# A change to a kernel

A Trainium2 kernel in raw Bass. Each change is traced through the code before it is run; then its result is given, and at the end why.

## The inputs

From the reference program:

~~~python
kernel_name = 'mk_dlrm_tower_d1_rec_r8_a82cc0'
~~~

The reference program's inputs, by name, type and shape:

~~~text
r_dense_features: float32 [2048, 128]
ids: int32 [2048, 26]
tbl_0: float32 [1000, 128]
tbl_1: float32 [1000, 128]
tbl_2: float32 [12500, 128]
tbl_3: float32 [1250, 128]
tbl_4: float32 [125000, 128]
tbl_5: float32 [1250, 128]
tbl_6: float32 [1250, 128]
tbl_7: float32 [1000, 128]
tbl_8: float32 [12500, 128]
tbl_9: float32 [1000, 128]
tbl_10: float32 [12500, 128]
tbl_11: float32 [1000, 128]
tbl_12: float32 [12500, 128]
tbl_13: float32 [1000, 128]
tbl_14: float32 [1000, 128]
tbl_15: float32 [12500, 128]
tbl_16: float32 [1000, 128]
tbl_17: float32 [12500, 128]
tbl_18: float32 [1000, 128]
tbl_19: float32 [1000, 128]
tbl_20: float32 [12500, 128]
tbl_21: float32 [1250, 128]
tbl_22: float32 [12500, 128]
tbl_23: float32 [1000, 128]
tbl_24: float32 [1000, 128]
tbl_25: float32 [1000, 128]
W_top1: float32 [607, 512]
b_top1: float32 [512]
W_top2: float32 [512, 256]
b_top2: float32 [256]
W_top3: float32 [256, 1]
~~~

## The kernel

This version passes the check below.

~~~python
from contextlib import ExitStack
import concourse.bass as bass
from concourse import mybir
F32 = mybir.dt.float32
F32R = mybir.dt.float32r
I32 = mybir.dt.int32
U32 = mybir.dt.uint32
ALU = mybir.AluOpType
ACT = mybir.ActivationFunctionType
P = 128
BATCH = 2048
D = 128
NF = 26
GROUP = 256
NGROUP = BATCH // GROUP
TILES = GROUP // P
NJ, NP = 4, 64
NQ = NP // TILES
SLOTS = 32
VOCAB = [1000, 1000, 12500, 1250, 125000, 1250, 1250, 1000, 12500, 1000, 12500, 1000, 12500,
         1000, 1000, 12500, 1000, 12500, 1000, 1000, 12500, 1250, 12500, 1000, 1000, 1000]
NX = 6
SMALL = 1000
VC = 8
VP = SMALL // VC
PICKED = [f for f in range(NF) if VOCAB[f] == SMALL][:NX]
GATHERED = [f for f in range(NF) if f not in PICKED]
NG = len(GATHERED)
ORDER = GATHERED + PICKED
NPAIR = NF * (NF + 1) // 2
PCH = [(c, min(P, NPAIR - c)) for c in range(0, NPAIR, P)]
OFF = [s * NF - s * (s - 1) // 2 for s in range(NF)]
H1, H2 = 512, 256
M1, M2 = H1 // P, H2 // P
RING = 3
STAGE = 3
HALF = (NX + 1) // 2
TRUNS = [(s, min(4, NG + 1 - s)) for s in range(0, NG + 1, 4)]
TUNITS = [(t, s, n) for t in range(TILES) for s, n in TRUNS]
GUNITS = NP // 4
GTUNITS = [list(range(f, min(f + 4, NF))) for f in range(0, NF, 4)]
PICK_UNITS = [list(range(k, min(k + 2, NX))) for k in range(0, NX, 2)]
FILL = {"G": [0], "GT": [1, 2], "ZT": [3], "L1": [4], "L2": [5], "L3": []}
LATE = 5
MIDDLE = 2
E0, E1, G0, G1, T0, T1, H0, H1B = range(8)
BANK = {("T", u): (E0, E1, T0, T1)[u % 4] for u in range(len(TUNITS))}
BANK |= {("G", u): (G0, G1, H0, H1B)[u % 4] for u in range(GUNITS)}
BANK |= {("GT", u): (T0, T1, G0, G1)[u % 4] for u in range(len(GTUNITS))}
BANK |= {("ZT", 0): G1, ("ZT", 1): T0, ("L1", 0): H0, ("L1", 1): H1B, ("L2", 0): H0, ("L2", 1): H1B, ("L3", 0): H0}
BANK |= {("PICK", u): (E0, E1)[u % 2] for u in range(len(PICK_UNITS))}
USES = list(BANK)
AHEAD = (GUNITS // TILES - 2, GUNITS // TILES - 2)
BEFORE = {use: sum(BANK[o] == BANK[use] for o in USES[:n]) for n, use in enumerate(USES)}
PER_GROUP = [sum(BANK[o] == b for o in USES) for b in range(8)]
EARLY = [sum(BANK[o] == b for o in USES if o[0] == "PICK") for b in range(8)]
FULL_PER_GROUP = [n - early for n, early in zip(PER_GROUP, EARLY)]
def build(nc, dense, idx, rows, gathered_tables, picked_tables, w1p, w1a, w1b, b1, w2, b2, w3,
          ident_in, vid_in, y):
    with ExitStack() as ctx:
        def sb(name, shape, dt=F32):
            return ctx.enter_context(nc.sbuf_tensor(name, shape, dt))
        def sem(name):
            return ctx.enter_context(nc.semaphore(name))
        idx_sb = [sb(f"idx{h}", [P, TILES, NG], U32) for h in (0, 1)]
        dense_sb = [sb(f"dense{h}", [P, TILES, D]) for h in (0, 1)]
        rows_sb = [sb(f"rows{q}", [P, HALF, GROUP], I32) for q in (0, 1)]
        E = sb("E", [P, 2 * TILES, NG, D])
        ET = sb("ET", [P, NP, NJ, SLOTS])
        shared = sb("shared", [P, max(STAGE * VC * D, NP * NF + BATCH)])
        raw = shared[:, 0:STAGE * VC * D].rearrange("p (n m) -> p n m", n=STAGE)
        G = shared[:, 0:NP * NF].rearrange("q (p f) -> q p f", p=NP)
        Z = shared[0:NP, NP * NF:NP * NF + NJ * NPAIR].rearrange("p (j m) -> p j m", j=NJ)
        y_row = shared[NP:NP + 1, NP * NF:NP * NF + BATCH]
        table_hi = sb("table_hi", [P, NX, VC * D], F32R)
        table_lo = sb("table_lo", [P, NX, VC * D], F32R)
        onehot = sb("onehot", [P, RING, VC, GROUP], F32R)
        zT_hi = sb("zT_hi", [P, len(PCH), GROUP], F32R)
        zT_lo = sb("zT_lo", [P, len(PCH), GROUP], F32R)
        xT_hi = sb("xT_hi", [P, GROUP], F32R)
        xT_lo = sb("xT_lo", [P, GROUP], F32R)
        h1T = sb("h1T", [P, M1, GROUP])
        h2T = sb("h2T", [P, M2, GROUP])
        ident = sb("ident", [P, P])
        vid = sb("vid", [P, VC])
        w1p_hi = sb("w1p_hi", [P, len(PCH), H1], F32R)
        w1p_lo = sb("w1p_lo", [P, len(PCH), H1], F32R)
        w1d_hi = sb("w1d_hi", [P, H1], F32R)
        w1d_lo = sb("w1d_lo", [P, H1], F32R)
        w1_raw = E[:, 2 * TILES - 1, :, :].rearrange("p a b -> p (a b)")
        w1p_raw = w1_raw[:, 0:len(PCH) * H1].rearrange("p (c m) -> p c m", c=len(PCH))
        w1a_raw = w1_raw[:, 3 * H1:4 * H1]
        w1b_raw = w1_raw[:, 4 * H1:5 * H1]
        w2_sb = sb("w2_sb", [P, M1, H2])
        w3_sb = sb("w3_sb", [P, M2])
        b1_sb = sb("b1_sb", [P, M1])
        b2_sb = sb("b2_sb", [P, M2])
        bank = [ctx.enter_context(nc.psum_tensor(f"bank_{n}", [P, 512], F32))
                for n in ("E0", "E1", "G0", "G1", "T0", "T1", "H0", "H1")]
        consts_loaded = sem("consts_loaded")
        weights_loaded = sem("weights_loaded")
        w1_loaded = sem("w1_loaded")
        idx_loaded = [sem(f"idx_loaded{h}") for h in (0, 1)]
        dense_loaded = [sem(f"dense_loaded{h}") for h in (0, 1)]
        rows_loaded = [sem(f"rows_loaded{q}") for q in (0, 1)]
        raw_loaded = [sem(f"raw_loaded{n}") for n in range(STAGE)]
        gathered = [[sem(f"gathered{n}_{k}") for k in range(len(TRUNS))] for n in range(2 * TILES)]
        hi_ready = sem("hi_ready")
        lo_ready = sem("lo_ready")
        w1d_sum = sem("w1d_sum")
        w1_hi_ready = sem("w1_hi_ready")
        w1_ready = sem("w1_ready")
        z_hi_ready = sem("z_hi_ready")
        x_lo_ready = sem("x_lo_ready")
        onehot_ready = sem("onehot_ready")
        onehot_used = sem("onehot_used")
        bank_full = [sem(f"bank_full{b}") for b in range(8)]
        bank_empty = [sem(f"bank_empty{b}") for b in range(8)]
        pe_turns = sem("pe_turns")
        pool_turns = sem("pool_turns")
        y_ready = sem("y_ready")
        y_stored = sem("y_stored")
        block = ctx.enter_context(nc.Block())
        def wait_empty(eng, use, i, h):
            b = BANK[use]
            eng.wait_ge(bank_empty[b], i * (2 * PER_GROUP[b]) + (h * PER_GROUP[b] + EARLY[b] + BEFORE[use] + 1))
        def wait_copied(eng, uses, i, h):
            for use in {BANK[u]: u for u in uses}.values():
                b = BANK[use]
                eng.wait_ge(bank_empty[b], i * (2 * PER_GROUP[b]) + (h * PER_GROUP[b] + EARLY[b] + BEFORE[use] + 2))
        def wait_full(eng, use, i, h):
            b = BANK[use]
            n = FULL_PER_GROUP[b]
            eng.wait_ge(bank_full[b], i * (2 * n) + (h * n + BEFORE[use] + 1))
        def picked(i, h, k):
            return i * (2 * NX) + (h * NX + k + 1)
        def group_no(i, h):
            return i * 2 + h
        def et_slots(tile, s, n):
            return ET[:, NQ * tile:NQ * (tile + 1), :, s:s + n].rearrange("d q j f -> d f j q")
        @block.sync
        def _(sync):
            def load_gather_inputs(i, h):
                g = group_no(i, h)
                sync.dma_start(idx_sb[h][:, :, :],
                               idx[bass.ds(g * TILES, TILES), :, :].rearrange("t p f -> p t f")
                               ).then_inc(idx_loaded[h], 16)
                sync.dma_start(dense_sb[h][:, :, :],
                               dense[bass.ds(g * TILES, TILES), :, :].rearrange("t p d -> p t d")
                               ).then_inc(dense_loaded[h], 16)
            def load_rows(i, h, first=False):
                for q in (0, 1):
                    tables = range(q * HALF, min((q + 1) * HALF, NX))
                    if not first:
                        sync.wait_ge(onehot_ready, picked(i, h - 1, tables[-1]))
                    src = rows[:, tables[0]:tables[-1] + 1, bass.ds(group_no(i, h) * GROUP, GROUP)]
                    sync.dma_start(rows_sb[q][:, 0:len(tables), :], src.to_broadcast([P, len(tables), GROUP])
                                   ).then_inc(rows_loaded[q], 16)
            def load_raw(n):
                if n >= STAGE:
                    sync.wait_ge(lo_ready, n - STAGE + 1)
                src = picked_tables[n].rearrange("(p c) d -> p (c d)", c=VC)
                for a, b in ((0, 112), (112, VP)):
                    sync.dma_start(raw[a:b, n % STAGE, :], src[a:b, :]).then_inc(raw_loaded[n % STAGE], 16)
            load_gather_inputs(0, 0)
            load_raw(0)
            load_rows(0, 0, first=True)
            load_raw(1)
            load_raw(2)
            load_gather_inputs(0, 1)
            for n in range(3, NX):
                load_raw(n)
            load_rows(0, 1)
            with sync.Fori(1, NGROUP // 2) as i:
                for h in (0, 1):
                    wait_full(sync, ("T", len(TUNITS) - 1), i - 1, h)
                    load_gather_inputs(i, h)
                    load_rows(i, h)
            sync.wait_ge(y_ready, 1)
            sync.dma_start(y.rearrange("(a s) -> a s", a=1), y_row).then_inc(y_stored, 16)
            sync.wait_ge(y_stored, 16)
        @block.gpsimd
        def _(pool):
            with pool.Fori(0, NGROUP // 2) as i:
                for h in (0, 1):
                    pool.wait_ge(idx_loaded[h], i * 16 + 16)
                    pool.sem_inc(pool_turns, 1)
                    for t in range(TILES):
                        if (h, t) == (1, TILES - 1):
                            pool.wait_ge(w1_ready, 1)
                        for run, (s, n) in enumerate(TRUNS):
                            for table in range(max(s, 1) - 1, s + n - 1):
                                pool.indirect_dma_start(
                                    out=E[:, h * TILES + t, table, :], out_offset=None,
                                    in_=gathered_tables[table],
                                    in_offset=bass.IndirectOffsetOnAxis(ap=idx_sb[h][:, t, table:table + 1], axis=0),
                                ).then_inc(gathered[h * TILES + t][run], 16)
        @block.tensor
        def _(pe):
            def pick(k, i, h, first=False):
                use = ("PICK", k // 2)
                pe.wait_ge(onehot_ready, picked(i, h, k))
                if k % 2 == 0 and not first:
                    wait_empty(pe, use, i, h - 1)
                for c in range(VC):
                    for part in (table_hi, table_lo):
                        last = nc.tensor.matmul(
                            bank[BANK[use]][:, (k % 2) * GROUP:(k % 2 + 1) * GROUP],
                            part[0:VP, k, c * D:(c + 1) * D], onehot[0:VP, k % RING, c, :],
                            start=(c == 0 and part is table_hi), stop=(c == VC - 1 and part is table_lo))
                last.then_inc(onehot_used, 1)
            def fill(stage, i, h, more):
                if more:
                    for k in FILL[stage]:
                        pick(k, i, h + 1)
            def transpose_rows(t, i, h):
                pe.wait_ge(dense_loaded[h], i * 16 + 16)
                for u, (tile, s, n) in enumerate(TUNITS):
                    if tile != t:
                        continue
                    tables = n - (s == 0)
                    pe.wait_ge(gathered[h * TILES + t][s // 4], i * (16 * tables) + 16 * tables)
                    wait_empty(pe, ("T", u), i, h)
                    b = BANK["T", u]
                    for k in range(n):
                        src = dense_sb[h][:, t, :] if s + k == 0 else E[:, h * TILES + t, s + k - 1, :]
                        last = nc.tensor.transpose(bank[b][:, k * P:(k + 1) * P], src, ident[:, :])
                    last.then_inc(bank_full[b], 1)
            def gram(units, i, h):
                for u in units:
                    t, first = divmod(u, GUNITS // TILES)
                    if first == 0:
                        wait_copied(pe, [("T", n) for n, unit in enumerate(TUNITS) if unit[0] == t], i, h)
                    b = BANK["G", u]
                    wait_empty(pe, ("G", u), i, h)
                    for k in range(4):
                        p = 4 * u + k
                        last = nc.tensor.matmul(
                            bank[b][:, k * NJ * NF:(k + 1) * NJ * NF].rearrange("m (j f) -> m j f", j=NJ),
                            ET[:, p, :, :].rearrange("d j s -> d (j s)"), ET[:, p, :, 0:NF],
                            start=True, stop=True)
                    last.then_inc(bank_full[b], 1)
            def group(i, h, more=True):
                transpose_rows(0, i, h)
                gram(range(AHEAD[h]), i, h)
                transpose_rows(1, i, h)
                gram(range(AHEAD[h], GUNITS), i, h)
                fill("G", i, h, more)
                wait_copied(pe, [("G", u) for u in range(GUNITS)], i, h)
                for u, slots in enumerate(GTUNITS):
                    b = BANK["GT", u]
                    wait_empty(pe, ("GT", u), i, h)
                    pe.sem_inc(pe_turns, 1)
                    for k, s in enumerate(slots):
                        last = nc.tensor.transpose(bank[b][0:NP, k * P:(k + 1) * P], G[:, :, s], ident[:, :])
                    last.then_inc(bank_full[b], 1)
                fill("GT", i, h, more)
                wait_copied(pe, [("GT", u) for u in range(len(GTUNITS))], i, h)
                pe.sem_inc(pe_turns, 1)
                for u, chunks in ((0, (0, 1)), (1, (2,))):
                    b = BANK["ZT", u]
                    for c in chunks:
                        c0, n = PCH[c]
                        for j in range(NJ):
                            col = (c - chunks[0]) * GROUP + j * NP
                            last = nc.tensor.transpose(bank[b][0:n, col:col + NP],
                                                       Z[:, j, c0:c0 + n], ident[0:NP, 0:NP])
                    last.then_inc(bank_full[b], 1)
                fill("ZT", i, h, more)
                pe.wait_ge(x_lo_ready, i * 2 + (h + 1))
                wait_copied(pe, [("ZT", 0), ("ZT", 1)], i, h)
                for u in (0, 1):
                    b = BANK["L1", u]
                    for k in (0, 1):
                        m = 2 * u + k
                        out = bank[b][:, k * GROUP:(k + 1) * GROUP]
                        cols = slice(m * P, (m + 1) * P)
                        for n, (w, x) in enumerate(((w1d_hi, xT_hi), (w1d_hi, xT_lo), (w1d_lo, xT_hi))):
                            nc.tensor.matmul(out, w[:, cols], x[:, :], start=(n == 0), stop=False)
                        for c, (c0, n) in enumerate(PCH):
                            for w, z in ((w1p_hi, zT_hi), (w1p_hi, zT_lo), (w1p_lo, zT_hi)):
                                last = nc.tensor.matmul(out, w[0:n, c, cols], z[0:n, c, :], start=False,
                                                        stop=(c == len(PCH) - 1 and w is w1p_lo))
                    last.then_inc(bank_full[b], 1)
                fill("L1", i, h, more)
                wait_copied(pe, [("L1", 0), ("L1", 1)], i, h)
                for u in range(M2):
                    b = BANK["L2", u]
                    for c in range(M1):
                        last = nc.tensor.matmul(bank[b][:, 0:GROUP], w2_sb[:, c, u * P:(u + 1) * P], h1T[:, c, :],
                                                start=(c == 0), stop=(c == M1 - 1))
                    last.then_inc(bank_full[b], 1)
                fill("L2", i, h, more)
                wait_copied(pe, [("L2", 0), ("L2", 1)], i, h)
                b = BANK["L3", 0]
                for c in range(M2):
                    last = nc.tensor.matmul(bank[b][0:1, 0:GROUP], w3_sb[:, c:c + 1], h2T[:, c, :],
                                            start=(c == 0), stop=(c == M2 - 1))
                last.then_inc(bank_full[b], 1)
                fill("L3", i, h, more)
            for k in range(NX):
                pe.wait_ge(lo_ready, k + 1)
                pick(k, 0, 0, first=(k // 2 < 2))
            pe.wait_ge(consts_loaded, 16 * 2)
            pe.wait_ge(weights_loaded, 16 * 4)
            pe.wait_ge(w1_ready, 1)
            with pe.Fori(0, NGROUP // 2 - 1) as i:
                group(i, 0)
                group(i, 1)
            group(NGROUP // 2 - 1, 0)
            group(NGROUP // 2 - 1, 1, more=False)
        @block.scalar
        def _(act):
            def copy_rows(units, i, h):
                for u in units:
                    t, s, n = TUNITS[u]
                    b = BANK["T", u]
                    wait_full(act, ("T", u), i, h)
                    if s == 0:
                        nc.scalar.activation(xT_hi[:, :].rearrange("d (j t q) -> d j t q", j=NJ, t=TILES)[:, :, t, :],
                                             bank[b][:, 0:P].rearrange("d (j q) -> d j q", j=NJ), ACT.Copy)
                    nc.scalar.activation(et_slots(t, s, n),
                                         bank[b][:, 0:n * P].rearrange("d (f j q) -> d f j q", f=n, j=NJ),
                                         ACT.Copy).then_inc(bank_empty[b], 1)
            def copy_picked(unit, i, h):
                ks = PICK_UNITS[unit]
                b = BANK["PICK", unit]
                act.wait_ge(onehot_used, picked(i, h, ks[-1]))
                s, n = NG + 1 + ks[0], len(ks)
                nc.scalar.activation(ET[:, :, :, s:s + n].rearrange("d p j f -> d f j p"),
                                     bank[b][:, 0:n * GROUP].rearrange("d (f j p) -> d f j p", f=n, j=NJ),
                                     ACT.Copy).then_inc(bank_empty[b], 1)
            def fill(stage, i, h, more):
                if more:
                    for unit, ks in enumerate(PICK_UNITS):
                        if ks[-1] in FILL[stage]:
                            copy_picked(unit, i, h + 1)
            def copy_gram(units, i, h):
                for u in units:
                    b = BANK["G", u]
                    wait_full(act, ("G", u), i, h)
                    for j in range(NJ):
                        src = bank[b][32 * j:32 * j + 32, 0:4 * NJ * NF].rearrange("m (k j f) -> m k j f", k=4, j=NJ)
                        last = nc.scalar.activation(G[32 * j:32 * j + 32, 4 * u:4 * u + 4, :], src[:, :, j, :],
                                                    ACT.Copy)
                    last.then_inc(bank_empty[b], 1)
            def group(i, h, more=True):
                even = [u for u in range(len(TUNITS)) if u % 2 == 0]
                copy_rows([u for u in even if TUNITS[u][0] == 0], i, h)
                copy_gram(range(AHEAD[h]), i, h)
                copy_rows([u for u in even if TUNITS[u][0] == 1], i, h)
                copy_gram(range(AHEAD[h], GUNITS), i, h)
                fill("G", i, h, more)
                for u, slots in enumerate(GTUNITS):
                    b = BANK["GT", u]
                    wait_full(act, ("GT", u), i, h)
                    for k, s in enumerate(slots):
                        src = bank[b][0:NP, k * P:(k + 1) * P].rearrange("p (j f) -> p j f", j=NJ)
                        last = nc.scalar.activation(Z[:, :, OFF[s]:OFF[s] + NF - s], src[:, :, s + 1:NF + 1], ACT.Copy)
                    last.then_inc(bank_empty[b], 1)
                fill("GT", i, h, more)
                wait_full(act, ("ZT", 0), i, h)
                nc.scalar.activation(zT_hi[:, 0:2, :], bank[BANK["ZT", 0]][:, :].rearrange("m (c s) -> m c s", c=2),
                                     ACT.Copy).then_inc(z_hi_ready, 1)
                wait_full(act, ("ZT", 1), i, h)
                n = PCH[2][1]
                nc.scalar.activation(zT_hi[0:n, 2, :], bank[BANK["ZT", 1]][0:n, 0:GROUP], ACT.Copy
                                     ).then_inc(z_hi_ready, 1)
                fill("ZT", i, h, more)
                b = BANK["L1", 0]
                wait_full(act, ("L1", 0), i, h)
                for m in (0, 1):
                    last = nc.scalar.activation(h1T[:, m, :], bank[b][:, m * GROUP:(m + 1) * GROUP], ACT.Relu,
                                                bias=b1_sb[:, m:m + 1])
                last.then_inc(bank_empty[b], 1)
                fill("L1", i, h, more)
                b = BANK["L2", 0]
                wait_full(act, ("L2", 0), i, h)
                nc.scalar.activation(h2T[:, 0, :], bank[b][:, 0:GROUP], ACT.Relu,
                                     bias=b2_sb[:, 0:1]).then_inc(bank_empty[b], 1)
                fill("L2", i, h, more)
                b = BANK["L3", 0]
                wait_full(act, ("L3", 0), i, h)
                out = y_row[:, bass.ds(group_no(i, h) * GROUP, GROUP)]
                nc.scalar.activation(out.rearrange("a (t j q) -> a j t q", t=TILES, j=NJ),
                                     bank[b][0:1, 0:GROUP].rearrange("a (j t q) -> a j t q", j=NJ, t=TILES),
                                     ACT.Copy).then_inc(bank_empty[b], 1)
                fill("L3", i, h, more)
            act.dma_start(vid[:, :], vid_in).then_inc(consts_loaded, 16)
            act.dma_start(ident[:, :], ident_in).then_inc(consts_loaded, 16)
            for b in range(8):
                act.sem_inc(bank_empty[b], 1)
            act.dma_start(b1_sb[:, :], b1).then_inc(weights_loaded, 16)
            act.dma_start(b2_sb[:, :], b2).then_inc(weights_loaded, 16)
            act.dma_start(w3_sb[:, :], w3).then_inc(weights_loaded, 16)
            for n in range(NX):
                act.wait_ge(raw_loaded[n % STAGE], 32 * (n // STAGE + 1))
                nc.scalar.activation(table_hi[0:VP, n, :], raw[0:VP, n % STAGE, :], ACT.Copy).then_inc(hi_ready, 1)
                if n == 1:
                    act.dma_start(w1p_raw[:, 0:2, :], w1p[0:2 * P, :].rearrange("(c p) m -> p c m", p=P)
                                  ).then_inc(w1_loaded, 16)
                    act.dma_start(w1p_raw[0:PCH[2][1], 2, :], w1p[2 * P:NPAIR, :]).then_inc(w1_loaded, 16)
                    act.dma_start(w1a_raw, w1a).then_inc(w1_loaded, 16)
                    act.dma_start(w1b_raw, w1b).then_inc(w1_loaded, 16)
                    act.dma_start(w2_sb[:, :, :], w2.rearrange("(c p) m -> p c m", p=P)).then_inc(weights_loaded, 16)
                if n == NX - 2:
                    act.wait_ge(w1_loaded, 16 * 4)
                    nc.scalar.activation(w1p_hi[:, 0:2, :], w1p_raw[:, 0:2, :], ACT.Copy).then_inc(w1_hi_ready, 1)
                    nc.scalar.activation(w1p_hi[0:PCH[2][1], 2, :], w1p_raw[0:PCH[2][1], 2, :], ACT.Copy
                                         ).then_inc(w1_hi_ready, 1)
                    act.wait_ge(w1d_sum, 1)
                    nc.scalar.activation(w1d_hi[:, :], w1a_raw, ACT.Copy).then_inc(w1_hi_ready, 1)
                for unit, ks in enumerate(PICK_UNITS):
                    if ks[-1] == n - 1:
                        copy_picked(unit, 0, 0)
            copy_picked(len(PICK_UNITS) - 1, 0, 0)
            with act.Fori(0, NGROUP // 2 - 1) as i:
                group(i, 0)
                group(i, 1)
            group(NGROUP // 2 - 1, 0)
            group(NGROUP // 2 - 1, 1, more=False)
            wait_copied(act, [("L3", 0)], NGROUP // 2 - 1, 1)
            act.sem_inc(y_ready, 1)
        @block.vector
        def _(dve):
            def make_onehot(k, i, h, first=False):
                q = k // HALF
                if k % HALF == 0:
                    dve.wait_ge(rows_loaded[q], i * 32 + 16 * (h + 1))
                if k >= RING:
                    dve.wait_ge(onehot_used, picked(i, h, k - RING))
                elif not first:
                    dve.wait_ge(onehot_used, picked(i, h - 1, k + RING if k + RING < NX else k))
                for c in range(VC):
                    last = nc.vector.tensor_scalar(onehot[0:VP, k % RING, c, :], rows_sb[q][0:VP, k % HALF, :],
                                                   vid[0:VP, c:c + 1], None, op0=ALU.is_equal)
                last.then_inc(onehot_ready, 1)
            def copy_rows(units, i, h):
                for u in units:
                    t, s, n = TUNITS[u]
                    b = BANK["T", u]
                    wait_full(dve, ("T", u), i, h)
                    if s == 0:
                        nc.vector.tensor_copy(xT_hi[:, :].rearrange("d (j t q) -> d j t q", j=NJ, t=TILES)[:, :, t, :],
                                              bank[b][:, 0:P].rearrange("d (j q) -> d j q", j=NJ))
                    nc.vector.tensor_copy(et_slots(t, s, n),
                                          bank[b][:, 0:n * P].rearrange("d (f j q) -> d f j q", f=n, j=NJ)
                                          ).then_inc(bank_empty[b], 1)
            def group(i, h, more=True):
                copy_rows([u for u in range(len(TUNITS)) if u % 2 and TUNITS[u][0] == 0], i, h)
                if more:
                    for k in range(MIDDLE):
                        make_onehot(k, i, h + 1)
                copy_rows([u for u in range(len(TUNITS)) if u % 2 and TUNITS[u][0] == 1], i, h)
                wait_copied(dve, [("T", u) for u, (_, s, _) in enumerate(TUNITS) if s == 0], i, h)
                nc.vector.tensor_tensor(xT_lo[:, :].rearrange("d (j p) -> d j p", j=NJ),
                                        ET[:, :, :, 0].rearrange("d p j -> d j p"),
                                        xT_hi[:, :].bitcast(F32).rearrange("d (j p) -> d j p", j=NJ),
                                        op=ALU.subtract).then_inc(x_lo_ready, 1)
                if more:
                    for k in range(MIDDLE, LATE):
                        make_onehot(k, i, h + 1)
                for u, (c0, c1, n) in enumerate(((0, 2, P), (2, 3, PCH[2][1]))):
                    b = BANK["ZT", u]
                    dve.wait_ge(z_hi_ready, i * 4 + (2 * h + u + 1))
                    nc.vector.tensor_tensor(zT_lo[0:n, c0:c1, :],
                                            bank[b][0:n, 0:(c1 - c0) * GROUP].rearrange("m (c s) -> m c s", c=c1 - c0),
                                            zT_hi[0:n, c0:c1, :].bitcast(F32),
                                            op=ALU.subtract).then_inc(bank_empty[b], 1)
                if more:
                    for k in range(LATE, NX):
                        make_onehot(k, i, h + 1)
                b = BANK["L1", 1]
                wait_full(dve, ("L1", 1), i, h)
                for m in (2, 3):
                    last = nc.vector.tensor_scalar(h1T[:, m, :], bank[b][:, (m - 2) * GROUP:(m - 1) * GROUP],
                                                   b1_sb[:, m:m + 1], 0.0, op0=ALU.add, op1=ALU.max)
                last.then_inc(bank_empty[b], 1)
                b = BANK["L2", 1]
                wait_full(dve, ("L2", 1), i, h)
                nc.vector.tensor_scalar(h2T[:, 1, :], bank[b][:, 0:GROUP], b2_sb[:, 1:2], 0.0,
                                        op0=ALU.add, op1=ALU.max).then_inc(bank_empty[b], 1)
            nc.vector.memset(ET[:, :, :, NF + 1:SLOTS], 0.0)
            dve.wait_ge(consts_loaded, 32)
            for n in range(NX):
                if n == NX - 1:
                    dve.wait_ge(w1_loaded, 16 * 4)
                    nc.vector.tensor_tensor(w1a_raw, w1a_raw, w1b_raw, op=ALU.add).then_inc(w1d_sum, 1)
                    dve.wait_ge(w1_hi_ready, 3)
                    nc.vector.tensor_tensor(w1p_lo[:, 0:2, :], w1p_raw[:, 0:2, :], w1p_hi[:, 0:2, :].bitcast(F32),
                                            op=ALU.subtract)
                    m = PCH[2][1]
                    nc.vector.tensor_tensor(w1p_lo[0:m, 2, :], w1p_raw[0:m, 2, :], w1p_hi[0:m, 2, :].bitcast(F32),
                                            op=ALU.subtract)
                    nc.vector.tensor_tensor(w1d_lo[:, :], w1a_raw, w1d_hi[:, :].bitcast(F32),
                                            op=ALU.subtract).then_inc(w1_ready, 1)
                make_onehot(n, 0, 0, first=True)
                dve.wait_ge(hi_ready, n + 1)
                nc.vector.tensor_tensor(table_lo[0:VP, n, :], raw[0:VP, n % STAGE, :],
                                        table_hi[0:VP, n, :].bitcast(F32), op=ALU.subtract).then_inc(lo_ready, 1)
            with dve.Fori(0, NGROUP // 2 - 1) as i:
                group(i, 0)
                group(i, 1)
            group(NGROUP // 2 - 1, 0)
            group(NGROUP // 2 - 1, 1, more=False)
def _pair_row(a, b):
    f, g = min(a, b), max(a, b)
    return D + NF + f * (2 * NF - f - 1) // 2 + g - f - 1
def kernel(**inputs):
    import numpy as np
    import concourse.bacc as bacc
    from concourse.bass_utils import run_bass_kernel_spmd
    ids = np.ascontiguousarray(inputs["ids"])
    w1 = np.ascontiguousarray(inputs["W_top1"])
    order = [D + f for f in ORDER]
    for a in range(NF):
        order += [_pair_row(ORDER[a], ORDER[b]) for b in range(a + 1, NF)]
    vid = (VC * np.arange(P)[:, None] + np.arange(VC)[None, :]).astype(np.float32)
    host = {
        "dense": np.ascontiguousarray(inputs["r_dense_features"]).reshape(BATCH // P, P, D),
        "idx": np.ascontiguousarray(ids[:, GATHERED]).reshape(BATCH // P, P, NG),
        "rows": np.ascontiguousarray(ids[:, PICKED].T.reshape(NX, NGROUP, TILES, NJ, NQ).transpose(0, 1, 3, 2, 4)
                                     ).reshape(1, NX, BATCH),
        "w1p": np.ascontiguousarray(w1[order]),
        "w1a": np.ascontiguousarray(w1[:D]),
        "w1b": np.ascontiguousarray(w1[-D:]),
        "b1": np.ascontiguousarray(np.asarray(inputs["b_top1"]).reshape(M1, P).T),
        "w2": np.ascontiguousarray(inputs["W_top2"]),
        "b2": np.ascontiguousarray(np.asarray(inputs["b_top2"]).reshape(M2, P).T),
        "w3": np.ascontiguousarray(np.asarray(inputs["W_top3"]).reshape(M2, P).T),
        "ident": np.eye(P, dtype=np.float32),
        "vid": vid,
    }
    for f in range(NF):
        host[f"tbl_{f}"] = np.ascontiguousarray(inputs[f"tbl_{f}"])
    nc = bacc.Bacc("TRN2", target_bir_lowering=False, num_devices=1)
    ap = {k: nc.dram_tensor(f"in_{k}", a.shape, mybir.dt.from_np(a.dtype), kind="ExternalInput").ap()
          for k, a in host.items()}
    y = nc.dram_tensor("y", (BATCH,), F32, kind="ExternalOutput").ap()
    build(nc, ap["dense"], ap["idx"].bitcast(U32), ap["rows"],
          [ap[f"tbl_{f}"] for f in GATHERED], [ap[f"tbl_{f}"] for f in PICKED],
          ap["w1p"], ap["w1a"], ap["w1b"], ap["b1"], ap["w2"], ap["b2"], ap["w3"], ap["ident"], ap["vid"], y)
    r = run_bass_kernel_spmd(nc, [{f"in_{k}": a for k, a in host.items()}], core_ids=[0])
    return r.results[0]["y"].reshape(BATCH, 1)
~~~

## The check

Each version is built for the chip and then run in the instruction-level simulator with its race detector on. The run must end, and the outputs must be finite and agree with the reference within bounds. A version can fail by a data race, a semaphore race, a deadlock, NaN or inf, wrong values, a read of memory that it has not written, or a refusal by the build. The simulator fills memory that was never written with NaN and refuses most reads of bytes that still belong to an earlier tile.

## Change 1, to the kernel above

~~~diff
--- before.py
+++ after.py
@@ -16,7 +16,8 @@
 TILES = GROUP // P
 NJ, NP = 4, 64
 NQ = NP // TILES
-SLOTS = 32
+SLOTS = NF + 1
+ROWS = NJ * SLOTS - 1
 VOCAB = [1000, 1000, 12500, 1250, 125000, 1250, 1250, 1000, 12500, 1000, 12500, 1000, 12500,
          1000, 1000, 12500, 1000, 12500, 1000, 1000, 12500, 1250, 12500, 1000, 1000, 1000]
 NX = 6
@@ -55,6 +56,12 @@
 PER_GROUP = [sum(BANK[o] == b for o in USES) for b in range(8)]
 EARLY = [sum(BANK[o] == b for o in USES if o[0] == "PICK") for b in range(8)]
 FULL_PER_GROUP = [n - early for n, early in zip(PER_GROUP, EARLY)]
+def gram_steps(units):
+    steps = []
+    for u in units:
+        steps += [(v, j) for v, j in ((u, 3), (u - 1, 1), (u, 2), (u - 1, 0)) if v in units]
+    return steps + [(units[-1], 1), (units[-1], 0)]
+GRAM_STEPS = [gram_steps(range(n)) + gram_steps(range(n, GUNITS)) for n in AHEAD]
 def build(nc, dense, idx, rows, gathered_tables, picked_tables, w1p, w1a, w1b, b1, w2, b2, w3,
           ident_in, vid_in, y):
     with ExitStack() as ctx:
@@ -69,7 +76,7 @@
         ET = sb("ET", [P, NP, NJ, SLOTS])
         shared = sb("shared", [P, max(STAGE * VC * D, NP * NF + BATCH)])
         raw = shared[:, 0:STAGE * VC * D].rearrange("p (n m) -> p n m", n=STAGE)
-        G = shared[:, 0:NP * NF].rearrange("q (p f) -> q p f", p=NP)
+        G = shared[0:ROWS, 0:NP * NF].rearrange("q (p f) -> q p f", p=NP)
         Z = shared[0:NP, NP * NF:NP * NF + NJ * NPAIR].rearrange("p (j m) -> p j m", j=NJ)
         y_row = shared[NP:NP + 1, NP * NF:NP * NF + BATCH]
         table_hi = sb("table_hi", [P, NX, VC * D], F32R)
@@ -118,6 +125,7 @@
         bank_empty = [sem(f"bank_empty{b}") for b in range(8)]
         pe_turns = sem("pe_turns")
         pool_turns = sem("pool_turns")
+        block_copied = sem("block_copied")
         y_ready = sem("y_ready")
         y_stored = sem("y_stored")
         block = ctx.enter_context(nc.Block())
@@ -134,6 +142,8 @@
             eng.wait_ge(bank_full[b], i * (2 * n) + (h * n + BEFORE[use] + 1))
         def picked(i, h, k):
             return i * (2 * NX) + (h * NX + k + 1)
+        def blocks_until(h, step):
+            return sum(j > 0 for _, j in GRAM_STEPS[h][:GRAM_STEPS[h].index(step) + 1])
         def group_no(i, h):
             return i * 2 + h
         def et_slots(tile, s, n):
@@ -236,8 +246,8 @@
                     for k in range(4):
                         p = 4 * u + k
                         last = nc.tensor.matmul(
-                            bank[b][:, k * NJ * NF:(k + 1) * NJ * NF].rearrange("m (j f) -> m j f", j=NJ),
-                            ET[:, p, :, :].rearrange("d j s -> d (j s)"), ET[:, p, :, 0:NF],
+                            bank[b][0:ROWS, k * NJ * NF:(k + 1) * NJ * NF].rearrange("m (j f) -> m j f", j=NJ),
+                            ET[:, p, :, :].rearrange("d j s -> d (j s)")[:, 1:], ET[:, p, :, 0:NF],
                             start=True, stop=True)
                     last.then_inc(bank_full[b], 1)
             def group(i, h, more=True):
@@ -252,7 +262,8 @@
                     wait_empty(pe, ("GT", u), i, h)
                     pe.sem_inc(pe_turns, 1)
                     for k, s in enumerate(slots):
-                        last = nc.tensor.transpose(bank[b][0:NP, k * P:(k + 1) * P], G[:, :, s], ident[:, :])
+                        last = nc.tensor.transpose(bank[b][0:NP, k * NJ * SLOTS:k * NJ * SLOTS + ROWS],
+                                                   G[:, :, s], ident[0:ROWS, 0:ROWS])
                     last.then_inc(bank_full[b], 1)
                 fill("GT", i, h, more)
                 wait_copied(pe, [("GT", u) for u in range(len(GTUNITS))], i, h)
@@ -336,14 +347,17 @@
                         if ks[-1] in FILL[stage]:
                             copy_picked(unit, i, h + 1)
             def copy_gram(units, i, h):
-                for u in units:
+                for u, j in gram_steps(units):
                     b = BANK["G", u]
-                    wait_full(act, ("G", u), i, h)
-                    for j in range(NJ):
-                        src = bank[b][32 * j:32 * j + 32, 0:4 * NJ * NF].rearrange("m (k j f) -> m k j f", k=4, j=NJ)
-                        last = nc.scalar.activation(G[32 * j:32 * j + 32, 4 * u:4 * u + 4, :], src[:, :, j, :],
-                                                    ACT.Copy)
-                    last.then_inc(bank_empty[b], 1)
+                    rows = SLOTS * j + NF
+                    src = bank[b][0:rows, 0:4 * NJ * NF].rearrange("m (k j f) -> m k j f", k=4, j=NJ)
+                    if j == NJ - 1:
+                        wait_full(act, ("G", u), i, h)
+                    else:
+                        act.wait_ge(block_copied, i * (2 * (NJ - 1) * GUNITS)
+                                    + (h * (NJ - 1) * GUNITS + blocks_until(h, (u, j + 1))))
+                    nc.scalar.activation(G[0:rows, 4 * u:4 * u + 4, :], src[:, :, j, :],
+                                         ACT.Copy).then_inc(block_copied if j else bank_empty[b], 1)
             def group(i, h, more=True):
                 even = [u for u in range(len(TUNITS)) if u % 2 == 0]
                 copy_rows([u for u in even if TUNITS[u][0] == 0], i, h)
@@ -355,8 +369,8 @@
                     b = BANK["GT", u]
                     wait_full(act, ("GT", u), i, h)
                     for k, s in enumerate(slots):
-                        src = bank[b][0:NP, k * P:(k + 1) * P].rearrange("p (j f) -> p j f", j=NJ)
-                        last = nc.scalar.activation(Z[:, :, OFF[s]:OFF[s] + NF - s], src[:, :, s + 1:NF + 1], ACT.Copy)
+                        src = bank[b][0:NP, k * NJ * SLOTS:(k + 1) * NJ * SLOTS].rearrange("p (j f) -> p j f", j=NJ)
+                        last = nc.scalar.activation(Z[:, :, OFF[s]:OFF[s] + NF - s], src[:, :, s:NF], ACT.Copy)
                     last.then_inc(bank_empty[b], 1)
                 fill("GT", i, h, more)
                 wait_full(act, ("ZT", 0), i, h)
@@ -480,7 +494,6 @@
                 wait_full(dve, ("L2", 1), i, h)
                 nc.vector.tensor_scalar(h2T[:, 1, :], bank[b][:, 0:GROUP], b2_sb[:, 1:2], 0.0,
                                         op0=ALU.add, op1=ALU.max).then_inc(bank_empty[b], 1)
-            nc.vector.memset(ET[:, :, :, NF + 1:SLOTS], 0.0)
             dve.wait_ge(consts_loaded, 32)
             for n in range(NX):
                 if n == NX - 1:
~~~

### Trace

1. The hunks in order.
- `SLOTS` 32 → 27, and `ROWS` = 4*27-1 = 107.
- `gram_steps` and `GRAM_STEPS` give an order for the ACT copies of the gram banks.
- `G` shrinks to partitions 0..106 of `shared`.
- A semaphore `block_copied` and a helper `blocks_until` are added.
- The gram matmul takes 107 stationary columns, from flat index 1, and writes rows 0..106.
- The G transposes read 107 partitions, use `ident[0:107, 0:107]`, and place outputs at pitch 108 in the GT banks.
- `copy_gram` copies nested row ranges from partition 0, in the new order.
- The Z copy reads `s:NF` at pitch 27.
- The DVE memset of ET slots 27..31 goes.

2. Is every ET element that is read also written, now that the memset is gone? There are 20 gathered tables, so `TRUNS` runs over slots 0..20. `copy_picked` writes from `NG + 1 + ks[0]`: 21,22, then 23,24, then 25,26. That makes 27 slots, exactly `SLOTS`. The memset covered 27..31, which no longer exist. It carried no increment, so no wait goes with it. The three prologue pick units are copied before ACT's first `group`. PE's first gram follows pick matmuls on PE, but do those imply the copies? In gram, `wait_copied` for the T units covers E0 and E1: tile 0 has units 0..5, and the last uses are u=4 on E0 and u=5 on E1. PE also called `wait_empty` for ("T",0) and ("T",1), which count `EARLY`: 2 for E0 and 1 for E1. PICK units 0 and 2 use E0, unit 1 uses E1. All three copies are therefore counted.

3. Which row does each slot land on? The stationary is `"d j s -> d (j s)"` sliced `[:, 1:]`, so (j, s) is on row 27j+s-1. The slots 1..26 of block j take rows 27j..27j+25: 0..25, 27..52, 54..79, 81..106. The slice has 107 columns and the output `bank[b][0:ROWS, ...]` has 107 rows; they match. The moving operand is 4*26 = 104 columns, and four of them fill 416 of 512. The operand starts one fp32 in, which is element aligned. Four `start=True` matmuls share a bank. Each clears written-bits and no data, as the Trainium skill says under "PSUM — Partial Sum Buffer", and none of these accumulates later, so the clearing costs nothing.

4. Do the nested copies leave the right block in each row? `rows = SLOTS * j + NF` gives 107, 80, 53, 26 for j = 3, 2, 1, 0. Executed in that order, rows 80..106 keep j=3, rows 53..79 keep j=2, rows 26..52 keep j=1, rows 0..25 hold j=0. The needed rows 81..106, 54..79, 27..52, 0..25 all lie inside. Rows 26, 53 and 80 hold a slot 0 product, finite and not needed. Every start is partition 0, and ACT may read PSUM and write SBUF. Correctness hinges on the write order of overlapping rows.

5. Is that order enforced? `gram_steps(range(6))` yields (0,3),(0,2); then (1,3),(0,1),(1,2),(0,0); then (2,3),(1,1),(2,2),(1,0); up to (5,3),(4,1),(5,2),(4,0),(5,1),(5,0). `range(6,16)` starts (6,3),(6,2), because 5 is not in units. Each (u,j) appears once, after (u,j+1).

6. Semaphore values, first group. (0,3) increments to 1. (0,2) waits `blocks_until(0,(0,3))` = 1, then increments to 2. (1,3) makes 3. (0,1) waits for (0,2): 2, then makes 4. (1,2) waits for (1,3): 3, makes 5. (0,0) waits for (0,1): 4, and increments `bank_empty[G0]`. Middle: the first range contributes 18, so (6,3) makes 19 and (6,2) waits 19. Last: (15,1) makes 48 and (15,0) waits 48. The group base is `h * 3 * 16` = 48 and the iteration base 96, equal to what is issued. For the final group i=3, h=1 the base is 336 and the end is 384. No drift.

7. Could a different increment meet such a wait? Only ACT increments `block_copied`. The Trainium skill gives ScalarE as strict FIFO in "TensorE: Matmul & The Clock Gate"; the counts therefore rise in issue order, and value N belongs to the Nth block. Later increments sit behind the counted ones in the same stream. Each wait names an earlier ACT instruction, so it cannot block itself.

8. Does one `bank_empty` increment cover all four reads of a unit? It is on j=0, which waited on j=1, which waited on j=2, and that on j=3. The chain is complete before PE may rewrite the bank or transpose G. One increment per unit remains, so `BEFORE` and `PER_GROUP` still hold.

9. Does delaying (u-1,0) behind `wait_full` of u create a cycle? PE writes unit u after the bank of u-4 is emptied, and ACT empties u-4 during step u-3. At u=4, PE needs (0,0), which needs full(1) only. At the range end (5,1),(5,0) follow without another full wait, before `copy_rows` for tile 1. PE may block in `transpose_rows(1)` on T banks; ACT has by then what it needs, since grams 0..5 were issued earlier. Nothing circles.

10. Is a next-group (0,3) write ordered against PE's G transposes? ACT waits on `bank_full` of the new gram unit, issued by PE after those transposes, and matmuls complete in program order. The first G write against `raw` reads by DVE: PE waits `lo_ready` up to 6 before any gram. ACT's own reads of `raw` end before `hi_ready`, on which DVE's `lo_ready` depends. Covered.

11. The GT side. Input is `G[:, :, s]` = [107, 64] and identity [107, 107], output [64, 107], at k*108. Rows 0..106 of G are all written for all 64 p: 16 units of 4. The furthest output column is 3*108+106 = 430, inside 512. Is the unwritten column 107 read? The view takes 108, but `src[:, :, s:NF]` stops at f=25, so the top column is 81+25 = 106. Column 27j+f holds slot f+1, so f = s..25 gives slots s+1..26, as `OFF[s]` and width `NF - s` expect; s=25 gives one column.

12. Remaining ET users. `et_slots` and `copy_picked` keep three free dimensions with steps 1, 27, 108; `xT_lo` reads slot 0 at steps 108 and 27. Sizes follow `SLOTS`. ET and G shrink. `y_row` on partition 64 starts at column 1664, past G's last 1663. `GRAM_STEPS` comes after `AHEAD` and `GUNITS` in the module. One more semaphore is small against the 256 on the core, of which some are reserved.

13. Weighing. The riskiest new access is the overlapping write `G[0:rows, 4*u:4*u+4, :]`, closed by `act.wait_ge(block_copied, ... blocks_until(h, (u, j + 1)))`. The row arithmetic, GT pitch and counts agree, and no unwritten byte is read. What doubt remains lies with a builder rule on the odd 107-wide fp32 operands, on which the Trainium skill does not say anything adverse. The forecast is a pass.

Verdict before the run: it passes the check (chance of passing: 91 in 100).

### Result

The version passed the check.

## Why change 1 passed

A near version failed with a data race:

~~~text
RaceCondition: Single-core race (core 0)
WRITE(shared) without proper synchronization with prior op WRITE(shared) which is Activation instruction #27, but this WRITE is only synchronized with Activation instructions through #26.
Prior Instruction I-2175 : ACT Activation wait:S[bank_full2]>=R[Activation_tmp_2166] out=[dt.float32@shared_set:[[3712, 107], [1, 104]]] in=[dt.float32@bank_G0_set+78:[[512, 107], [104, 4], [1, 26]], 0, 1, 0] func=ActivationFunctionType.Copy 
Current Instruction I-2176 : ACT Activation out=[dt.float32@shared_set:[[3712, 80], [1, 104]]] in=[dt.float32@bank_G0_set+52:[[512, 80], [104, 4], [1, 26]], 0, 1, 0] func=ActivationFunctionType.Copy 
~~~

From that version to this one:

~~~diff
--- before.py
+++ after.py
@@ -57,4 +57,10 @@
 EARLY = [sum(BANK[o] == b for o in USES if o[0] == "PICK") for b in range(8)]
 FULL_PER_GROUP = [n - early for n, early in zip(PER_GROUP, EARLY)]
+def gram_steps(units):
+    steps = []
+    for u in units:
+        steps += [(v, j) for v, j in ((u, 3), (u - 1, 1), (u, 2), (u - 1, 0)) if v in units]
+    return steps + [(units[-1], 1), (units[-1], 0)]
+GRAM_STEPS = [gram_steps(range(n)) + gram_steps(range(n, GUNITS)) for n in AHEAD]
 def build(nc, dense, idx, rows, gathered_tables, picked_tables, w1p, w1a, w1b, b1, w2, b2, w3,
           ident_in, vid_in, y):
@@ -120,4 +126,5 @@
         pe_turns = sem("pe_turns")
         pool_turns = sem("pool_turns")
+        block_copied = sem("block_copied")
         y_ready = sem("y_ready")
         y_stored = sem("y_stored")
@@ -136,4 +143,6 @@
         def picked(i, h, k):
             return i * (2 * NX) + (h * NX + k + 1)
+        def blocks_until(h, step):
+            return sum(j > 0 for _, j in GRAM_STEPS[h][:GRAM_STEPS[h].index(step) + 1])
         def group_no(i, h):
             return i * 2 + h
@@ -339,12 +348,15 @@
                             copy_picked(unit, i, h + 1)
             def copy_gram(units, i, h):
-                for u in units:
+                for u, j in gram_steps(units):
                     b = BANK["G", u]
-                    wait_full(act, ("G", u), i, h)
-                    for j in reversed(range(NJ)):
-                        rows = SLOTS * j + NF
-                        src = bank[b][0:rows, 0:4 * NJ * NF].rearrange("m (k j f) -> m k j f", k=4, j=NJ)
-                        last = nc.scalar.activation(G[0:rows, 4 * u:4 * u + 4, :], src[:, :, j, :], ACT.Copy)
-                    last.then_inc(bank_empty[b], 1)
+                    rows = SLOTS * j + NF
+                    src = bank[b][0:rows, 0:4 * NJ * NF].rearrange("m (k j f) -> m k j f", k=4, j=NJ)
+                    if j == NJ - 1:
+                        wait_full(act, ("G", u), i, h)
+                    else:
+                        act.wait_ge(block_copied, i * (2 * (NJ - 1) * GUNITS)
+                                    + (h * (NJ - 1) * GUNITS + blocks_until(h, (u, j + 1))))
+                    nc.scalar.activation(G[0:rows, 4 * u:4 * u + 4, :], src[:, :, j, :],
+                                         ACT.Copy).then_inc(block_copied if j else bank_empty[b], 1)
             def group(i, h, more=True):
                 even = [u for u in range(len(TUNITS)) if u % 2 == 0]
~~~

The place most easily broken is the nested copy in `copy_gram`. The j=3 copy writes rows 0..106 of `G`, j=2 rows 0..79, j=1 rows 0..52 and j=0 rows 0..25, all into the same 104 columns. The right result needs exactly that write order. It is kept by `act.wait_ge(block_copied, ... blocks_until(h, (u, j + 1)))`, with an increment of `block_copied` attached to each of the copies j=3, 2 and 1 (the j=0 copy increments `bank_empty` instead).

The near version issued the same four copies with `reversed(range(NJ))` and one increment, on the last. Its message names the pair: I-2175 writes `[[3712, 107], [1, 104]]` from offset 78 (3*26, j=3), and I-2176 writes `[[3712, 80], [1, 104]]` from offset 52 (2*26, j=2). The second is synchronised only through Activation #26, while the first is #27. The rule comes from the message: the checker does not accept issue order on ACT as ordering two overlapping writes. The skill calls ScalarE's queue strict FIFO, but gives no rule for back-to-back overlapping writes; what the near version does on a chip was not run.

In the passing kernel the copies wrote `G[32 * j:32 * j + 32, ...]`, disjoint rows, so no order was needed among them.

The trace in hindsight. The forecast was right. Steps 4 to 6 decided it: the rows overlap, the order matters, and every `(u, j)` waits for `(u, j + 1)`. Recounted: 18 increments in the first range, 48 per group, bases 96 and 336, end 384; rows 107, 80, 53, 26; top GT column 430. The result settles, for build and simulator, the doubt in step 13 about "odd 107-wide fp32 operands". No step rested on left-out lines.

To carry over. When disjoint copies on ACT become nested copies that overwrite each other, check that each overlapping write is ordered after the one before by a wait that covers it or an explicit drain, and recount any semaphore waited on for this across ranges and loop trips.
